# A change to a kernel

A Trainium2 kernel in raw Bass. Each change is traced through the code before it is run; then its result is given, and at the end why.

## The inputs

From the reference program:

~~~python
kernel_name = 'mk_gnn_ffn_d2_gnn_r16_70a71f'
~~~

The reference program's inputs, by name, type and shape:

~~~text
x: float32 [6250, 256]
src: int32 [100000]
dst: int32 [100000]
edge_attr_64: float32 [100000, 64]
L0_gnn_u: float32 [64, 128]
L0_gnn_W1: float32 [448, 512]
L0_gnn_b1: float32 [512]
L0_gnn_W2: float32 [512, 256]
L0_gnn_b2: float32 [256]
L0_ffn_Wr: float32 [256, 8]
L0_ffn_br: float32 [8]
L0_ffn_W1: float32 [8, 256, 512]
L0_ffn_b1: float32 [8, 512]
L0_ffn_W2: float32 [8, 512, 256]
L0_ffn_b2: float32 [8, 256]
L0_ffn_gamma: float32 [256]
L0_ffn_beta: float32 [256]
L1_gnn_W: float32 [256, 256]
L1_ffn_gate_w: float32 [256, 8]
L1_ffn_gate_b: float32 [8]
L1_ffn_w1: float32 [8, 256, 1024]
L1_ffn_b1: float32 [8, 1024]
L1_ffn_w2: float32 [8, 1024, 256]
L1_ffn_b2: float32 [8, 256]
~~~

## The kernel

This version passes the check below. Parts that the changes do not touch are left out, as marked.

~~~python
import concourse.bass as bass
from concourse import mybir
from contextlib import ExitStack
NODES, EDGES, D, DE, DG = 6250, 100000, 256, 64, 128
P = 125
T, ET = NODES // P, EDGES // P
GT = 2
G, N = T // GT, GT * P
EB = 10
B = ET // EB
K = 5
HID0, HID1, HID2 = 512, 512, 1024
E, CAP = 8, 977
SLOTS = 1000
ST = SLOTS // P
HB = B // 2
CB = (4, 12, 8, 8, 8, 20, 12, 8)
CFIRST = tuple(sum(CB[:c]) for c in range(len(CB)))
CLAST = tuple(CFIRST[c] + CB[c] - 1 for c in range(len(CB)))
GA = 14
BR = 128
# ... lines 22 to 28 left out
ND = 5
DB = CFIRST[ND]
CAPS = (2, 3, 2, 2, 2)
RANGES = ((288, (0, 1), 0), (352, (2,), 0), (464, (3,), 0), (304, (4,), 0), (304, (4,), 304))
# ... lines 33 to 39 left out
KS = TB * sum(STEP_TILES[:-1])
# ... lines 41 to 47 left out
NB = NODES + 128
IW = 128 + E
FIRST_OF_RANGE = tuple(min(r for r in range(len(RANGES)) if c in RANGES[r][1]) for c in range(ND))
MADD = tuple((r, c) for r in range(len(RANGES)) for c in RANGES[r][1])
WP = GA // 2
# ... lines 53 to 59 stand in the diff
ZHALF = 7
ROW_PARTS = (slice(0, 120), slice(120, P))
PW = 16 * len(ROW_PARTS)
CT = ET // G
ZSEM = (0, 1, 2, 2, 3, 3, 4, 4)
HW = EB // 2
MEAN, RSTD, PROB = range(D, D + 3)
XW = D + 3
EPS = 1e-5
# ... lines 69 to 73 left out
    def __init__(self, sem=None):
        self.sem, self.base, self.k = sem, 0, 0
    def up(self):
        self.k += 1
        return 1
# ... lines 79 to 81 left out
    per = 0
# ... lines 83 to 85 left out
        per = steps.value() - had
# ... lines 87 to 103 left out
def build(nc, a, out):
    f32, f32r, bf16, i32, u32 = mybir.dt.float32, mybir.dt.float32r, mybir.dt.bfloat16, mybir.dt.int32, mybir.dt.uint32
    ALU, ACT, AX = mybir.AluOpType, mybir.ActivationFunctionType, mybir.AxisListType.X
    ctx = ExitStack()
    with ctx:
        def sb(name, shape, dt=f32):
            return ctx.enter_context(nc.sbuf_tensor(name, shape, dt))
# ... lines 111 to 116 left out
        def dram(name, rows, cols):
            return nc.dram_tensor(name, (rows, cols), f32, kind="Internal").ap()
# ... lines 119 to 124 left out
        tab_kept = dram("tab_kept", BR, 2 * ND * TB + ND)
        sorted_ends = nc.dram_tensor("sorted_ends", (BR, 2, KS), f32, kind="Internal").ap()
        x3_rows = dram("x3_rows", NODES, XW)
        x_area = area("x", [128, T * D])
        x = x_area[0:P, :].rearrange("p (t d) -> p t d", t=T)
        big = area("big", [128, T * D])
        mid = area("mid", [128, 10240])
        hT = area("hT", [128, 2, 8, N])
        xg_area = area("xg", [P, 2 * GT * D])
        xg = xg_area[:, :].rearrange("p (s t d) -> p s t d", s=2, t=GT)
# ... lines 135 to 150 stand in the diff
        ones = ones_all[0:P, :]
        iota_f = sb("lo_iota", [128, 2 * P])
        lo_iota = iota_f[0:P, :]
# ... lines 154 to 175 left out
        mv1 = sb("mv1", [P, T, 2])
        rstd1 = sb("rstd1", [P, T])
# ... lines 178 to 180 left out
        dis = sb("dis", [P, T])
# ... lines 182 to 201 left out
        ps = ctx.enter_context(nc.psum_tensor("ps", [128, 8, 512], f32))
        lo_near, hi_near, one_near = ps[:, 7, 256:256 + BR], ps[0:P, 7, 256 + BR:256 + BR + T], ps[0:P, 7, 256 + BR + T:257 + BR + T]
        def cut(area, rows, at, size):
            return area[0:rows, at:at + size], at + size
        rowb, o = cut(big, P, 0, 2 * EB * P)
        S, o = cut(big, P, o, 2 * EB * P)
# ... lines 208 to 210 left out
        S = S.rearrange("p (s t q) -> p s t q", s=2, t=EB)
# ... lines 212 to 238 left out
        rows2, o = cut(big, BR, 0, NS * GA * RW)
        node_hot, _ = cut(big, BR, o, 2 * GA * BR)
        rows2 = rows2.rearrange("p (s t d) -> p s t d", s=NS, t=GA)
        node_hot = node_hot.rearrange("p (s t q) -> p s t q", s=2, t=GA)
        ohl, o = cut(big, P, o, CT * P)
        ohh, o = cut(big, P, o, CT * T)
# ... lines 245 to 250 stand in the diff
        raw_i = mid[0:100, 7200:9200].bitcast(i32).rearrange("t (k c p) -> t k c p", k=2, c=8)
        raw_f = mid[0:100, 5200:7200].rearrange("t (k c p) -> t k c p", k=2, c=8)
        hits = [mid[0:P, (2 + k) * ET:(3 + k) * ET] for k in range(2)]
        agg = mid[0:BR, 0:TB * DE].rearrange("p (t d) -> p t d", t=TB)
        keep, o = cut(mid, BR, 3200, 2 * GA * NK)
# ... lines 256 to 264 left out
        def over(name, area, at, shape):
            return nc.alloc_sbuf_tensor_at(name, shape, f32r, offset=place[area] + 4 * at)
# ... lines 267 to 271 left out
        wB1_hi = over("wB1_hi", "mid", 4096, [128, 2, 2 * HID1])
        wB2_hi = over("wB2_hi", "mid", 6144, [128, 8, D])
        xB_hi = over("xB_hi", "mid", 8192, [128, 2, 2, N])
        xB_lo = over("xB_lo", "mid", 9192 + 24, [128, 2, 2, N])
        h0_whole = ends[:, 0:2 * 8 * N].rearrange("p (s m n) -> p s m n", s=2, m=8)
        h0_lo = over("h0_lo", "ends", 0, [128, 2, 8, N])
# ... lines 278 to 285 stand in the diff
        accT = big[:, 0:2 * NB].rearrange("p (c n) -> p c n", c=2)
        mg4 = mid[0:P, 0:4 * HW * D].rearrange("p (s t d) -> p s t d", s=4, t=HW)
        onto = mid[0:P, 5120:5120 + 4 * HW * WN].rearrange("p (s t q) -> p s t q", s=4, t=HW)
        adj = over("adj", "mid", 7040, [128, 2, 512])
        node_sel, o = cut(mid, BR, 8064, 2 * 5 * BR // 2)
# ... lines 291 to 294 left out
        for _, c in MADD:
# ... lines 296 to 302 left out
        kept_dst, o = cut(hT_flat, BR, o, KS)
# ... lines 304 to 308 left out
        kept_lo = xTg[:, :, :, :].rearrange("p a c n -> p (a c n)")[:, 0:KS]
        idx4 = idx_a[:, :, :].rearrange("p s (j k) -> p (s j) k", j=2)
        tab_in = ends[:, 2800:2800 + 2 * ND * TB + ND]
# ... lines 312 to 324 stand in the diff
        g50 = xg[:, :, :, :].rearrange("p s t d -> p (s t d)")[:, 0:16 * T].rearrange("p (k t) -> p k t", k=16)
        prob = row3[:, :, PROB - D]
        acc_gate = wk_area[0:P, 0:2 * T * E].rearrange("p (t c e) -> p t c e", t=T, c=2)
        x_gate = yb[:, :, :, :].rearrange("p s t d -> p (s t d)")[:, 0:T * E]
        x_now = xh[:, 0, 0, :]
        xT1 = ends[:, KEPT:KEPT + 2 * P].rearrange("p (c n) -> p c n", c=2)
# ... lines 331 to 334 left out
        mean_part, o = cut(ends, P, o, T * E)
        in_row, o = cut(ends, P, o, T * E)
        tiles_before, o = cut(ends, P, o, T * E)
        expert_hot, o = cut(ends, P, o, T * E // 2)
        assert o <= KEPT
# ... lines 340 to 357 stand in the diff
        xT_lo = over("xT_lo", "x", 4000, [128, 2, 2, N])
        h_whole = x_area[:, 5000:5000 + 8 * N].rearrange("p (m n) -> p m n", m=8)
        w1_hi = [over("w1_hi0", "x", 7000, [128, 2, HID2]), over("w1_hi1", "big", XE, [128, 2, HID2])]
        w2_hi = [over("w2_hi0", "x", 7000 + 2 * HID2, [128, 8, D]), over("w2_hi1", "big", XE + 2 * HID2, [128, 8, D])]
        w1_lo = over("w1_lo", "mid", 0, [128, 2, 2, HID2])
# ... lines 363 to 372 left out
        h_v = h_rows.rearrange("(t p) d -> p t d", p=P)
        hp_v = h_parts[0:NODES, :].rearrange("(t p) d -> p t d", p=P)
        ns_v = [t[0:NODES, :].rearrange("(t p) d -> p t d", p=P) for t in node_sum]
        x3_v = x3_rows.rearrange("(t p) d -> p t d", p=P)
        s_dve, s_pool = sem("dve_steps"), sem("pool_steps")
        s_raw, s_x, s_wA, s_cst, s_wB, s_b2r = sem("raw_ends_in"), sem("x_in"), sem("wA_in"), sem("small_in"), sem("wB_in"), sem("b2rows_in")
# ... lines 379 to 393 left out
        s_v0, s_r0, s_x0 = sem("ln0_var"), sem("ln0_rstd"), sem("ln0_rows")
# ... lines 395 to 399 left out
        s_kept, s_back, s_xhi, s_xlo, s_hBhi, s_hBlo = sem("ends_kept"), sem("ends_back"), sem("xn_hi"), sem("xn_lo"), sem("ffn0_hidden_hi"), sem("ffn0_hidden_lo")
        s_hB, s_hBe, s_oB, s_oBe = sem("ffn0_hidden_in_psum"), sem("ffn0_hidden_in_sbuf"), sem("ffn0_out_in_psum"), sem("ffn0_out_read")
        s_vB, s_rB = sem("lnB_var"), sem("lnB_rstd")
        s_v2, s_r2, s_x2, s_t2, s_t2e = sem("ln2_var"), sem("ln2_rstd"), sem("ln2_rows"), sem("ln2_T_in_psum"), sem("ln2_T_in_sbuf")
        s_hm, s_hrow, s_hw = sem("h_in_psum"), sem("h_in_sbuf"), [sem(f"h_written{i}") for i in range(2)]
# ... lines 405 to 414 left out
        s_hot, s_from = sem("slot_onehots_set"), sem("slot_indices_set")
        s_xe, s_wE = [sem(f"slot_rows_in{i}") for i in range(2)], [sem(f"wE_in{i}") for i in range(2)]
# ... lines 417 to 428 left out
        s_hplo, HPLO = s_h1, 2 * G
        s_endk, ENDK = s_raw, 32
        s_tabs, TABS = s_t1, G
# ... lines 432 to 437 stand in the diff
        s_tp, TP = [s_bA, s_bAset], 1
        QN = E * ST // GT
        QE = ST // GT
# ... lines 441 to 450 left out
        def _(sp):
# ... lines 452 to 499 left out
            sp.dma_start(tab_kept, btab).then_inc(s_kept, 16)
            sp.wait_ge(s_kset, ND * TB)
            sp.dma_start(sorted_ends, kept).then_inc(s_endk, 16)
# ... lines 503 to 506 left out
            for k in range(2):
# ... lines 508 to 512 left out
                with nc.allow_non_contiguous_dma(reason="a bias as a column"):
                    sp.dma_start(bB1[:, 4 * k:4 * k + 4],
# ... lines 515 to 538 stand in the diff
            def load_parts():
                for r in range(len(RANGES)):
# ... lines 541 to 554 left out
                for k in range(K):
                    sp.dma_start(tab[:, s, k], ns_v[k][:, bass.ds(g * GT, GT), :]).then_inc(s_drow[s], 16)
# ... lines 557 to 562 stand in the diff
                    sp.wait_ge(s_mt[k], 16 * EB // K * B)
                in_turns(sp, steps, load_tables, G, 2, 3, 2)
# ... lines 565 to 584 left out
            with nc.allow_non_contiguous_dma(reason="three columns of the experts' rows"):
                for p in ROW_PARTS:
                    sp.dma_start(x3_v[p, :, D:XW], row3[p]).then_inc(s_prob, 16)
            for i in range(2):
                sp.wait_ge(s_rows[i], PW * ((G + 1 - i) // 2))
            for k in range(OUT_COPIES):
                n = slice(k * NODES // OUT_COPIES, (k + 1) * NODES // OUT_COPIES)
                sp.dma_start(out[n, :], x3_rows[n, 0:D]).then_inc(s_base, 16)
# ... lines 593 to 599 left out
                sp.wait_ge(s_sc[s], 16 * GT * QN // 2)
            sp.wait_ge(s_base, 16 * OUT_COPIES)
# ... lines 602 to 607 stand in the diff
                act.dma_start(sorted_z[0][:, j * GA * RW:(j + 1) * GA * RW], z[:, 0:GA * RW]).then_inc(s_zreg[ZSEM[0]], 16)
            def low_column(b):
                c, k, n = chunk_of(b), b % NV, slice(b * EB, (b + 1) * EB)
                if b == CFIRST[c]:
# ... lines 612 to 617 left out
                act.activation(to_row[k], pos[:, n], ACT.Copy).then_inc(s_col, 1)
# ... lines 619 to 624 left out
            with nc.allow_non_contiguous_dma(reason="biases and u[0] as columns"):
                act.dma_start(b1A[:, :], a["L0_gnn_b1"].rearrange("(c p) -> p c", p=128)).then_inc(s_cst, 16)
                act.dma_start(u0[:, :], a["L0_gnn_u"][0:1, :].rearrange("a p -> p a")).then_inc(s_cst, 16)
            act.dma_start(b2A[:, :], row("L0_gnn_b2")).then_inc(s_cst, 16)
            act.dma_start(wr[:, :, :], a["L0_ffn_Wr"].rearrange("(c p) e -> p c e", p=128)).then_inc(s_cst, 16)
            act.dma_start(rt[:, 0, :], a["L0_ffn_br"].rearrange("(a e) -> a e", a=1)).then_inc(s_cst, 16)
            act.dma_start(gamma[:, :], row("L0_ffn_gamma")).then_inc(s_cst, 16)
            act.dma_start(beta[:, :], row("L0_ffn_beta")).then_inc(s_cst, 16)
            act.dma_start(wG[:, :, :], a["L1_gnn_W"].rearrange("(c p) e -> p c e", p=128)).then_inc(s_cst, 16)
            act.dma_start(gw[:, :, :], a["L1_ffn_gate_w"].rearrange("(c p) e -> p c e", p=128)).then_inc(s_cst, 16)
            act.dma_start(gb[:, :], row("L1_ffn_gate_b")).then_inc(s_cst, 16)
            for b in range(NV, XH_AT):
                low_column(b)
# ... lines 638 to 643 stand in the diff
                i_ = act.activation(biasA[:, m:m + 1], ps[:, 5, m:m + 1], ACT.Identity, bias=b1A[:, m:m + 1])
            i_.then_inc(s_bAset, 1)
            act.wait_ge(s_bAset, 1)
            blocks = iter(range(XH_AT, B))
            def T0_copy(g, s):
                act.wait_ge(s_t0, g + 1)
                act.activation(xTg[:, s], ps[:, s, 0:2 * N].rearrange("p (c n) -> p c n", c=2), ACT.Copy).then_inc(s_t0e, 1)
# ... lines 651 to 733 left out
            def x_hi(g, s):
                if not (isinstance(g, int) and g < 2):
                    act.wait_ge(s_hB, g * 4 - 4)
                act.activation(xB_hi[:, s], xnT[:, :, bass.ds(g * N, N)], ACT.Copy).then_inc(s_xhi, 1)
            def T2_copy(g, s):
# ... lines 739 to 751 stand in the diff
                    act.wait_ge(s_hBe, g * 4 + (i + 1))
                    act.activation(h_hi[:, s, 2 * i:2 * i + 2, :], h0_whole[:, s, 2 * i:2 * i + 2, :], ACT.Copy).then_inc(s_hBhi, 1)
                if not (isinstance(g, int) and g < 2):
                    act.wait_ge(s_oB, g - 1)
                for i in range(4):
                    act.wait_ge(s_hB, g * 4 + (i + 1))
# ... lines 758 to 830 left out
            def copy_turn(r, i):
                for m in range(4):
# ... lines 833 to 840 left out
                    hb = r * 16 + i * 4 + m + 2
# ... lines 842 to 853 left out
            def msg_copy(b, s=None):
# ... lines 855 to 859 left out
                act.activation(ms[:, s].rearrange("p (h t) d -> p h (t d)", h=5), ps[0:P, 0:5, :], ACT.Copy).then_inc(s_mcp, 1)
            def acc_gate_copy(g, s=None):
                s = g % 2 if s is None else s
                act.wait_ge(s_accT, ACCT + g + 1)
                act.activation(acc_gate[:, bass.ds(g * GT, GT)], ps[0:P, 2 * s:2 * s + 2, 0:2 * IW].rearrange("p t (c n) -> p t c n", c=2)[:, :, :, 128:IW], ACT.Copy).then_inc(s_l3, 1)
            def gate_copy(g, s=None):
                s = g % 2 if s is None else s
# ... lines 867 to 873 stand in the diff
                act.wait_ge(s_accT, ACCT + 1)
                act.activation(gate_sum, ps[0:P, 5, 0:E], ACT.Copy)
                in_turns(act, Steps(), acc_gate_copy, G, 2, 1, 2)
            with act.Else():
# ... lines 878 to 885 left out
                act.activation(gate_sum, ps[0:P, 5, 0:E], ACT.Copy).then_inc(s_t3e, 1)
# ... lines 887 to 915 left out
            def expert(e, es=None):
                last = isinstance(e, int) and e == E - 1
# ... lines 918 to 938 left out
        def _(pool):
# ... lines 940 to 962 left out
            nc.gpsimd.tensor_scalar(spare[:, :], iota_i[0:P, 0:1], float(NODES), None, ALU.add).then_inc(s_const, 1)
            def put_rows(b, k, c):
# ... lines 965 to 967 left out
                for i in range(EB):
                    nc.gpsimd.indirect_dma_start(sorted_rows[c], bass.IndirectOffsetOnAxis(to_row[k][:, i:i + 1], 0), va[k][:, i, :], None).then_inc(s_put[k], 16)
            def put_blocks(c, first, last):
                with pool.Fori(first // NV, last // NV) as i:
                    for k in range(NV):
                        put_rows(i * NV + k, k, c)
# ... lines 974 to 988 stand in the diff
            nc.gpsimd.tensor_tensor(dis[:, :], deg[:, :], neg_half[:, :], ALU.pow).then_inc(s_pool, steps.up())
            pool.wait_ge(s_pool, steps.value())
            nc.gpsimd.tensor_tensor(dis[:, :], dis[:, :], has[:, :], ALU.mult).then_inc(s_dis, 1)
            def mlp_roots(g, s=None):
                s = g % 2 if s is None else s
                root(s_v1, s_r1, g + 1, rstd1[:, bass.ds(g * GT, GT)], var2[:, s, :])
            in_turns(pool, steps, mlp_roots, G, 0, 3, 2)
            def hidden0_lo(g, s, quarters):
                for i in quarters:
                    m = slice(2 * i, 2 * i + 2)
# ... lines 999 to 1006 stand in the diff
                if not (fixed and g == 0):
                    root(s_vB, s_rB, g, rstd[:, 1 - s, :], var[:, 1 - s, :])
# ... lines 1009 to 1012 left out
                if not (fixed and g == 0):
                    root(s_v2, s_r2, g, rstd2[:, 1 - s, :], var2[:, 1 - s, :])
            hidden0_lo(0, 0, range(4))
            in_turns(pool, steps, ffn0, G, 4, 3, 2)
            root(s_vB, s_rB, G, rstd[:, (G - 1) % 2, :], var[:, (G - 1) % 2, :])
            h_lo_part(G - 3)
# ... lines 1019 to 1029 stand in the diff
                for i in range(HW):
                    nc.gpsimd.indirect_dma_start(mg4[:, s, i, :], None, h_rows, bass.IndirectOffsetOnAxis(idx4[:, s, i:i + 1], 0)).then_inc(s_gk[s], 16)
            def gather(b, s):
# ... lines 1033 to 1036 left out
                for i in range(EB):
                    nc.gpsimd.indirect_dma_start(mg[:, s, i, :], None, h_rows, bass.IndirectOffsetOnAxis(idx_a[:, s, i:i + 1], 0)).then_inc(s_gk[2 * s + i // HW], 16)
# ... lines 1039 to 1050 left out
            def gate_logits(first, last):
# ... lines 1052 to 1057 left out
                def settle():
                    pool.wait_ge(s_pool, steps.value())
# ... lines 1060 to 1068 left out
                nc.gpsimd.tensor_tensor(y, y, a_token(dis[:, n]), ALU.mult).then_inc(s_pool, steps.up())
                nc.gpsimd.tensor_tensor(m, x_gate.rearrange("p (t e) -> p t e", t=T)[:, n, :], m, ALU.subtract).then_inc(s_pool, steps.up())
# ... lines 1071 to 1076 left out
            with pool.If_eq(pool.to_reg(pool.value_load(in_order[0:1, 0:1], min_val=0, max_val=1)), 1):
                in_turns(pool, steps, gather_in_order, NHB, 4, 4, 4)
                for first, last in GATE_BATCHES:
                    gate_logits(first, last)
# ... lines 1081 to 1086 stand in the diff
            for c in range(T // EB):
                pool.wait_ge(s_col64, COL64 + c + 1)
                if c >= 2:
                    pool.wait_ge(s_grk, c)
                nc.gpsimd.tensor_tensor(token_parts[:, c % 2, :, 0, :], hi_hot[:, c % 2],
                                        hi_iota[:, c * EB:(c + 1) * EB].unsqueeze(2).to_broadcast([P, EB, E * ST]), ALU.mult).then_inc(s_tp[1], 1)
            def hidden_lo(q, s):
                if not (isinstance(q, int) and q < 2):
                    pool.wait_ge(s_o5, q - 1)
                for i in range(4):
                    m = slice(2 * i, 2 * i + 2)
                    pool.wait_ge(s_hhi, q * 4 + (i + 1))
                    nc.gpsimd.tensor_tensor(h_lo[:, s, m, :], h_whole[:, m, :], h_hi[:, s, m, :].bitcast(f32), ALU.subtract).then_inc(s_hlo, 1)
            def scatter_results(q, es, j):
# ... lines 1101 to 1111 stand in the diff
                for j in range(QE):
                    q, s = e * QE + j, j % 2
# ... lines 1114 to 1123 left out
            for i in range(2):
                pool.wait_ge(s_rows[i], PW * ((G + 1 - i) // 2))
            pool.wait_ge(s_prob, PW)
# ... lines 1127 to 1138 left out
        def _(dve):
# ... lines 1140 to 1142 left out
            def settle(c=st):
                dve.wait_ge(c.sem, c.value())
# ... lines 1145 to 1250 left out
            def x_stats(b, s=None, c=st):
# ... lines 1252 to 1259 left out
                settle(c)
                v.tensor_copy(mv1[:, bass.ds(tiles, 5), :], mv5[:, :, :]).then_inc(c.sem or s_dve, c.up())
# ... lines 1262 to 1268 stand in the diff
            v.tensor_copy(raw_f, raw_i).then_inc(s_start, 1)
# ... lines 1270 to 1274 left out
            for c in range(ND):
                b_ = EB * CFIRST[FIRST_OF[c]]
                v.tensor_scalar(windows[:, 2 * CFIRST[c]:2 * (CLAST[c] + 1)], dst_f[0:1, b_:b_ + 1].to_broadcast([1, 2 * CB[c]]),
                                float(NB - SPAN[c]), None, ALU.min).then_inc(s_dve, st.up())
            v.tensor_copy(windows[:, HB0:2 * B], dst_f[0:1, HB0 * HW:ET].rearrange("a (b k) -> a b k", k=HW)[:, :, 0:1].rearrange("a b k -> a (b k)")).then_inc(s_sch, 1)
            v.tensor_scalar(bk_ge[0:1, 0:ND * TB], btab[0:1, 0:ND * TB], float(min(CAPS)), None, ALU.is_gt).then_inc(s_dve, st.up())
            settle()
            v.tensor_scalar(bk_ge[0:1, TB:2 * TB], btab[0:1, TB:2 * TB], float(CAPS[1]), None, ALU.is_gt).then_inc(s_dve, st.up())
# ... lines 1283 to 1297 left out
            def count_hot(q, s):
# ... lines 1299 to 1301 left out
                v.tensor_tensor(ohh[:, s], hi_near.unsqueeze(1).to_broadcast([P, CT, T]),
                                hi[:, n].unsqueeze(2).to_broadcast([P, CT, T]), ALU.is_equal).then_inc(s_dve, st.up())
                v.tensor_tensor(ohl[:, s], lo_near[0:P, 0:P].unsqueeze(1).to_broadcast([P, CT, P]),
                                lo[:, n].unsqueeze(2).to_broadcast([P, CT, P]), ALU.is_equal).then_inc(s_csel, 1)
            def ln0_rows(g, s=None):
# ... lines 1307 to 1310 left out
                for t in range(GT):
                    n = bass.ds(g * GT + t, 1)
                    i_ = v.tensor_scalar(xg[:, s, t, :], x[:, n, :].rearrange("p a d -> p (a d)"),
# ... lines 1314 to 1319 stand in the diff
            dve.wait_ge(s_cmm, G)
# ... lines 1321 to 1324 left out
            def sorted_hot(g, s=None, kept=True):
# ... lines 1326 to 1331 left out
                v.tensor_tensor(node_hot[:, s % 2], lo_near.unsqueeze(1).to_broadcast([BR, GA, BR]),
                                rows2[:, s, :, CW:CW + 1].to_broadcast([BR, GA, BR]), ALU.is_equal).then_inc(s_hot2, 1)
# ... lines 1334 to 1472 left out
            def ffn0(g, s=None):
# ... lines 1474 to 1504 left out
                for t in range(GT):
# ... lines 1506 to 1512 stand in the diff
                rows = accT[:, :, bass.ds(word, WN)]
                dve.wait_ge(s_pair, hb + 1)
                if not (isinstance(hb, int) and hb == 0):
                    dve.wait_ge(s_acc, hb)
# ... lines 1517 to 1537 left out
            def select_turn(r, i):
                for m in range(4):
                    for k in range(3 * m, 3 * m + 3):
                        select_edges(r, i * 12 + k + 1, r * TB + k + 1, i)
                    hb = r * 16 + i * 4 + m - 1
# ... lines 1543 to 1617 left out
            def sum_tables(g, s, turn):
                c = unsorted
                dve.wait_ge(s_drow[s], turn * (16 * K) + 16 * (B // 2))
                for k in range(1, K):
                    o_ = acc[:, bass.ds(g * GT, GT), :] if k == K - 1 else yb[:, s]
                    v.tensor_tensor(o_, tab[:, s, 0] if k == 1 else yb[:, s], tab[:, s, k], ALU.add).then_inc(
# ... lines 1624 to 1626 left out
            def gate_constants(c):
                v.memset(in_row, 1.0).then_inc(c.sem, c.up())
                v.memset(tiles_before, 0.0).then_inc(c.sem, c.up())
# ... lines 1630 to 1636 stand in the diff
                settle(c)
                v.memset(in_row.rearrange("p (e t) -> p e t", e=E)[:, :, 0:1], 0.0).then_inc(c.sem, c.up())
            def gate_logits(first, c):
# ... lines 1640 to 1644 left out
                v.tensor_scalar(rstd1[:, n], mv1[:, n, 1:2].rearrange("p t a -> p (t a)"), EPS, None, ALU.add).then_inc(s_v3, 1)
                v.tensor_copy(row3[:, n, 0:1], mv1[:, n, 0:1]).then_inc(c.sem, c.up())
                v.tensor_tensor(y, acc_gate[:, n, 0, :], acc_gate[:, n, 1, :], ALU.add).then_inc(c.sem, c.up())
                settle(c)
                v.tensor_tensor(m, row3[:, n, 0:1].to_broadcast([P, k, E]), gate_sum.unsqueeze(1).to_broadcast([P, k, E]), ALU.mult).then_inc(c.sem, c.up())
                step(y, y, dis[:, n].unsqueeze(2).to_broadcast([P, k, E]), ALU.mult)
                step(m, x_gate.rearrange("p (t e) -> p t e", t=T)[:, n, :], m, ALU.subtract)
                step(l, m, y, ALU.add)
                dve.wait_ge(s_r3, 1)
# ... lines 1654 to 1663 stand in the diff
                for g in range(G):
                    add_sums(g, g % 2)
# ... lines 1666 to 1728 left out
            v.scalar_tensor_tensor(g50[:, 10, :], g50[:, 7, :], -float(P), g50[:, 5, :], ALU.mult, ALU.add).then_inc(s_dve, st.up())
            tt(g50[:, 9, :], g50[:, 9, :], g50[:, 7, :], ALU.add)
            v.scalar_tensor_tensor(g50[:, 11, :], g50[:, 5, :], float(CAP), g50[:, 9, :], ALU.is_lt, ALU.mult).then_inc(s_gate, 1)
            dve.wait_ge(s_gate, 4)
            settle()
            for c in range(T // EB):
                s, n = c % 2, slice(c * EB, (c + 1) * EB)
                if c >= 2:
# ... lines 1737 to 1748 stand in the diff
            ts(slot_none, slot_token, 0.0, float(NODES + 1), ALU.is_equal, ALU.mult)
            v.scalar_tensor_tensor(slot_to, slot_token, -1.0, slot_none, ALU.add, ALU.add).then_inc(s_dve, st.up())
            def split_weights(e, es, k):
                piece = weight_piece(k, w1E[:, es], w2E[:, es])
                dve.wait_ge(s_whi, e * 4 + (k + 1))
                v.tensor_tensor(weight_piece(k, w1_lo[:, es], w2_lo[:, es]), piece, weight_piece(k, w1_hi[es], w2_hi[es]).bitcast(f32),
                                ALU.subtract).then_inc(s_wlo, 1)
            def T5_lo(q, s):
                dve.wait_ge(s_t5hi, q + 1)
                v.tensor_tensor(xT_lo[:, s], ps[:, s, 0:2 * N].rearrange("p (c n) -> p c n", c=2), xT_hi[:, s].bitcast(f32), ALU.subtract).then_inc(s_t5lo, 1)
# ... lines 1759 to 1765 left out
            def expert_out(e, es=None):
                fixed = isinstance(e, int)
                es = e % 2 if es is None else es
                for j in range(QE):
# ... lines 1770 to 1772 left out
                    last = fixed and e == E - 1
# ... lines 1774 to 1783 left out
                    if not (last and j >= QE - 3):
                        _, es3, j3 = of_expert(e, es, j + 3)
# ... lines 1786 to 1820 left out
        def _(pe):
# ... lines 1822 to 1892 left out
            def bucket_sums(g, s=None):
                s = g % NS if s is None else s
                _, pairs = nc.values_load_multi_w_load_instructions(place_words[0:1, bass.ds(g * WP, WP)], engines=[pe.engine], min_val=0, max_val=4096 * 4096 - 1)
# ... lines 1896 to 2034 left out
            def adjacency(r, q, i):
                w, chunks, _ = RANGES[r]
# ... lines 2037 to 2136 left out
            for c in range(T // EB):
                pe.wait_ge(s_hot, c + 1)
# ... lines 2139 to 2145 stand in the diff
                pe.wait_ge(s_xn, q + 1)
                if not (isinstance(q, int) and q < 2):
# ... lines 2148 to 2177 left out
            def expert(e, es=None):
                last = isinstance(e, int) and e == E - 1
# ... lines 2180 to 2212 left out
    return run(nc, [arrays], core_ids=[0]).results[0]["out_0"]
~~~

## The check

Each version is built for the chip and then run in the instruction-level simulator with its race detector on. The run must end, and the outputs must be finite and agree with the reference within bounds. A version can fail by a data race, a semaphore race, a deadlock, NaN or inf, wrong values, a read of memory that it has not written, or a refusal by the build. The simulator fills memory that was never written with NaN and refuses most reads of bytes that still belong to an earlier tile.

## Change 1, to the kernel above

~~~diff
--- before.py
+++ after.py
@@ -53,7 +53,6 @@
 NV = 4
 NS = 4
 FAR = 65536.0
-ROOT_AT = 20
 XH_AT = 30
 A2_AT = 42
 WEIGHTS_AT = 28
@@ -135,16 +134,17 @@
         inv = sb("inv", [BR, TB])
         xh = sb("xh", [P, 2, GT, D])
         xTg = area("xTg", [128, 2, 2, N])
-        yb = sb("yb", [P, 2, GT, D])
-        wk_area = sb("wk", [P, 2 * GT * D])
-        wk = wk_area[:, :].rearrange("p (s t d) -> p s t d", s=2, t=GT)
+        yb_all = sb("yb", [128, 2, GT, D])
+        yb = yb_all[0:P, :, :, :]
+        wk_area = sb("wk", [128, 2 * GT * D])
+        wk = wk_area[0:P, :].rearrange("p (s t d) -> p s t d", s=2, t=GT)
         ends = area("ends", [128, 2 * 8 * N])
         KEPT = 3 * ET
         src_f, dst_f = ends[0:P, 0:ET], ends[0:P, ET:2 * ET]
         not_dst = ends[0:P, 2 * ET:KEPT]
         aT = ends[0:DE, KEPT:KEPT + 2 * N].rearrange("p (s n) -> p s n", s=2)
-        idx_a = sb("idx_a", [P, 2, EB], u32)
-        idx_b = sb("idx_b", [P, 2, EB], u32)
+        idx_all = [sb("idx_a", [128, 2, EB], u32), sb("idx_b", [128, 2, EB], u32)]
+        idx_a, idx_b = (i[0:P, :, :] for i in idx_all)
         ident = sb("ident", [128, 128])
         before = sb("before", [P, P])
         ones_all = sb("ones", [128, P])
@@ -245,6 +245,7 @@
         ohl = ohl.bitcast(bf16).rearrange("p (s t q) -> p s t q", s=2, t=CT)
         ohh = ohh.bitcast(bf16).rearrange("p (s t q) -> p s t q", s=2, t=CT)
         assert max(o, EB * max(CB) * TB) <= 11000
+        root_of, root_step = xg_area[:, 0:T], xg_area[:, T:2 * T]
         hi, lo = mid[0:P, 0:ET], mid[0:P, ET:2 * ET]
         hl_i = mid[0:P, 2 * ET:3 * ET].bitcast(i32)
         hl_w = mid[0:P, 3 * ET:4 * ET]
@@ -278,8 +279,10 @@
         h_hi = over("h_hi", "hT", 0, [128, 2, 8, N])
         wrow = wk[0:1, 0].rearrange("a t d -> a (t d)")[:, 0:2 * P].rearrange("a (k p) -> a k p", k=2)
         b2rows = wk[0:1, 1]
-        h_row = wk_area[:, GT * D:2 * GT * D].rearrange("p (t d) -> p t d", t=GT)
+        h_row = wk_area[0:P, GT * D:2 * GT * D].rearrange("p (t d) -> p t d", t=GT)
         h_part_r = over("h_part_r", "xg", 0, [P, GT, 2, D])
+        h_part_last = over("h_part_last", "mid", GT * 2 * D, [P, GT, 2, D])
+        h_row_last = mid[0:P, 0:GT * D].rearrange("p (t d) -> p t d", t=GT)
         mg = mid[0:P, 0:2 * EB * D].rearrange("p (s t d) -> p s t d", s=2, t=EB)
         ms = mid[0:P, 2 * EB * D:4 * EB * D].rearrange("p (s t d) -> p s t d", s=2, t=EB)
         acc = big[0:P, 0:T * D].rearrange("p (t d) -> p t d", t=T)
@@ -312,13 +315,13 @@
         near = ps[:, 6, 0:500]
         tab = mid[0:P, 0:2 * K * GT * D].rearrange("p (s k t d) -> p s k t d", s=2, k=K, t=GT)
         row3 = xg_area[:, 16 * T:(16 + XW - D) * T].rearrange("p (t c) -> p t c", t=T)
-        lo_hot, o = cut(big, P, 0, EB * P)
+        lo_hot, o = cut(big, P, 0, EB * 128)
         hi_hot, o = cut(big, P, o, EB * E * ST)
         token_parts, o = cut(big, P, o, 2 * EB * E * ST)
         lo_hot = lo_hot.bitcast(bf16).rearrange("p (s t q) -> p s t q", s=2, t=EB)
         hi_hot = hi_hot.bitcast(bf16).rearrange("p (s t q) -> p s t q", s=2, t=EB)
         token_parts = token_parts.bitcast(bf16).rearrange("p (s t k q) -> p s t k q", s=2, t=EB, k=2)
-        slot_token, slot_none, slot_from, slot_to = (wk_area[0:P, k * E * ST:(k + 1) * E * ST] for k in range(4))
+        slot_token, slot_none, slot_from, slot_to = (wk_area[:, k * E * ST:(k + 1) * E * ST] for k in range(4))
         slot_from, slot_to = slot_from.bitcast(u32), slot_to.bitcast(u32)
         gate = big[0:P, 8240:8240 + 10 * T * E].rearrange("p (k q) -> p k q", k=10)
         gate3 = gate.rearrange("p k (t e) -> p k t e", t=T)
@@ -340,18 +343,19 @@
         before_b, o = cut(ends, P, 3300, (P + 1) // 2)
         ones_b, o = cut(ends, P, o, (P + 1) // 2)
         hi_keys, o = cut(ends, P, o, E * ST // 2)
-        lo_keys, o = cut(ends, P, o, (P + 1) // 2)
+        lo_keys, o = cut(ends, P, o, 128 // 2)
         left, o = cut(ends, P, o, E)
         one_up, o = cut(ends, P, o, 1)
         expert_hot = expert_hot.bitcast(bf16)
         before_b, ones_b = before_b.bitcast(bf16)[:, 0:P], ones_b.bitcast(bf16)[:, 0:P]
-        hi_keys, lo_keys = hi_keys.bitcast(bf16), lo_keys.bitcast(bf16)[:, 0:P]
+        hi_keys, lo_keys = hi_keys.bitcast(bf16), lo_keys.bitcast(bf16)
         logit3, sum3, mean3, hot3 = (r.rearrange("p (t e) -> p t e", t=T) for r in (logit, sum_part, mean_part, expert_hot))
-        from_idx = idx_a[:, :, 0:ST]
-        out_idx = idx_b[:, :, 0:ST]
+        from_idx = idx_all[0][:, :, 0:ST]
+        out_idx = idx_all[1][:, :, 0:ST]
         XE = -(-2 * ST * XW // 8) * 8
         assert XE + 2 * HID2 + 8 * D <= 8240
-        xe = big[0:P, 0:2 * ST * XW].rearrange("p (s t d) -> p s t d", s=2, t=ST)
+        xe_all = big[:, 0:2 * ST * XW].rearrange("p (s t d) -> p s t d", s=2, t=ST)
+        xe = xe_all[0:P, :, :, :]
         w1E = mid[:, 0:2 * 2 * HID2].rearrange("p (s c f) -> p s c f", s=2, c=2)
         w2E = mid[:, 4096:4096 + 2 * 8 * D].rearrange("p (s c d) -> p s c d", s=2, c=8)
         h_lo = over("h_lo", "x", 0, [128, 2, 8, N])
@@ -432,6 +436,8 @@
         s_lnb, LNB = s_v0, 1
         s_z, Z1 = s_csel, G
         s_yr, YR = s_hist, 3 * len(CB)
+        s_spare, SPARE = s_back, 16
+        s_hlast, HLAST = [s_cst, s_wA], [160, 64]
         s_m3, M3 = s_pos, len(CB)
         s_gl, GL = s_words, len(CB)
         s_col64, COL64 = s_deg, 1
@@ -515,24 +521,30 @@
                                  a["L0_ffn_b1"][bass.ds(e, 1)].rearrange("a (c p) -> p (a c)", p=128)).then_inc(s_wB, 16)
                 sp.dma_start(b2rows[:, k, :], a["L0_ffn_b2"][bass.ds(e, 1)]).then_inc(s_b2r, 16)
             def store_h(g, s=None):
+                last = isinstance(g, int) and g == G - 1
+                row_, part_ = (h_row_last, h_part_last) if last else (h_row, h_part_r)
                 if isinstance(g, int) and g == G - 2:
                     sp.wait_ge(s_oB, G)
                     sp.dma_start(ends[0:P, 0:KEPT], ends_kept).then_inc(s_back, 16)
+                    sp.dma_start(tab_in, tab_kept).then_inc(s_back, 16)
+                    sp.dma_start(kept_dst, sorted_ends[:, 1, :]).then_inc(s_back, 16)
+                if last:
+                    sp.wait_ge(s_hm, G)
+                    sp.dma_start(kept_lo, sorted_ends[:, 0, :]).then_inc(s_back, 16)
                 sp.wait_ge(s_hplo, HPLO + g + 1)
                 for p in ROW_PARTS:
-                    sp.dma_start(h_v[p, bass.ds(g * GT, GT), :], h_row[p]).then_inc(s_hw[0], 16)
-                    sp.dma_start(hp_v[p, bass.ds(g * GT, GT), :], h_part_r[p, :, :, :].bitcast(f32).rearrange("p t k d -> p t (k d)")).then_inc(s_hw[1], 16)
+                    sp.dma_start(h_v[p, bass.ds(g * GT, GT), :], row_[p]).then_inc(s_hlast[0] if last else s_hw[0], 16)
+                for p in ROW_PARTS:
+                    sp.dma_start(hp_v[p, bass.ds(g * GT, GT), :], part_[p, :, :, :].bitcast(f32).rearrange("p t k d -> p t (k d)")).then_inc(s_hlast[1] if last else s_hw[1], 16)
             in_turns(sp, steps, store_h, G, 2, 3, 2)
-            sp.dma_start(tab_in, tab_kept).then_inc(s_back, 16)
-            sp.dma_start(kept_dst, sorted_ends[:, 1, :]).then_inc(s_back, 16)
-            sp.dma_start(kept_lo, sorted_ends[:, 0, :]).then_inc(s_back, 16)
-            for k in range(2):
-                sp.wait_ge(s_hw[k], PW * G)
+            sp.wait_ge(s_hw[1], PW * (G - 1))
             def load_h(r, h, q, i, slot):
                 if not (isinstance(i, int) and q + 12 * i < 3):
                     sp.wait_ge(s_prod, PROD + q + 12 * i - 2)
                 sp.dma_start(h_in_r[:, slot].bitcast(f32).rearrange("p k d -> p (k d)"), h_parts.rearrange("(b p) d -> b p d", p=BR)[bass.ds(h, 1)].rearrange("a p d -> p (a d)")).then_inc(s_hin[slot], 16)
             def h_turn(r, i):
+                if isinstance(i, int) and (r, i) == (0, 3):
+                    sp.wait_ge(s_hlast[1], HLAST[1] + PW)
                 for k in range(12):
                     q = r * TB + k + 1
                     load_h(r, i * 12 + k + 1, q, i, q % 3)
@@ -557,6 +569,7 @@
             with sp.If_eq(sp.to_reg(sp.value_load(in_order[0:1, 0:1], min_val=0, max_val=1)), 1):
                 load_parts()
             with sp.Else():
+                sp.wait_ge(s_hlast[1], HLAST[1] + PW)
                 sp.wait_ge(s_branch, 1)
                 in_turns(sp, steps, load_dst, B, 2, 2, 2)
                 for k in range(K):
@@ -602,6 +615,7 @@
         @block.scalar
         def _(act):
             steps = Steps()
+            act.dma_start(yb_all[P:128, :, :, :].rearrange("p s t d -> p (s t d)"), a["edge_attr_64"][0:48, :].rearrange("(p r) d -> p (r d)", p=128 - P)).then_inc(s_spare, 16)
             act.wait_ge(s_start, 1)
             act.wait_ge(s_va[0], 16)
             for j in range(CG[0]):
@@ -638,6 +652,8 @@
                 j = b - NV
                 if j < T // EB:
                     act.dma_start(x[:, j * EB:(j + 1) * EB, :], x_in[:, j * EB:(j + 1) * EB, :]).then_inc(s_x, 16)
+            act.wait_ge(s_v0, 1)
+            act.activation(rstd1[:, :], root_of, ACT.Sqrt).then_inc(s_r0, 1)
             act.wait_ge(s_bA, 1)
             act.wait_ge(s_cst, 160)
             for m in range(4):
@@ -739,13 +755,15 @@
                 act.wait_ge(s_t2, g + 1)
                 act.activation(xTg[:, s], ps[:, 0, 0:2 * N].rearrange("p (c n) -> p c n", c=2), ACT.Copy).then_inc(s_t2e, 1)
             def h_copy(g, s):
+                last = isinstance(g, int) and g == G - 1
+                row_, part_ = (h_row_last, h_part_last) if last else (h_row, h_part_r)
                 act.wait_ge(s_hm, g + 1)
-                if not (isinstance(g, int) and g == 0):
+                if not (last or isinstance(g, int) and g == 0):
                     for k in range(2):
                         act.wait_ge(s_hw[k], g * PW)
                 for t in range(GT):
-                    act.activation(h_row[:, t], ps[0:P, 7, t * D:(t + 1) * D], ACT.Copy, scale=dis[:, bass.ds(g * GT + t, 1)])
-                    i_ = act.activation(h_part_r[:, t, 0], ps[0:P, 7, t * D:(t + 1) * D], ACT.Copy, scale=dis[:, bass.ds(g * GT + t, 1)])
+                    act.activation(row_[:, t], ps[0:P, 7, t * D:(t + 1) * D], ACT.Copy, scale=dis[:, bass.ds(g * GT + t, 1)])
+                    i_ = act.activation(part_[:, t, 0], ps[0:P, 7, t * D:(t + 1) * D], ACT.Copy, scale=dis[:, bass.ds(g * GT + t, 1)])
                 i_.then_inc(s_hrow, 1)
             def hidden0(g, s):
                 def hi(i):
@@ -867,7 +885,7 @@
                 act.wait_ge(s_t3, g + 1)
                 act.activation(xTg[:, s], ps[:, 2 + s, 0:2 * N].rearrange("p (c n) -> p c n", c=2), ACT.Copy).then_inc(s_t3e, 1)
             act.wait_ge(s_sched, 1)
-            act.wait_ge(s_back, 64)
+            act.wait_ge(s_back, SPARE + 64)
             with act.If_eq(act.to_reg(act.value_load(in_order[0:1, 0:1], min_val=0, max_val=1)), 1):
                 act.activation(x_now, x[:, 0, :], ACT.Copy).then_inc(s_t3e, 1)
                 in_order_copies()
@@ -974,15 +992,12 @@
             def root(ready, done, n, out_, in_):
                 pool.wait_ge(ready, n)
                 nc.gpsimd.tensor_tensor(out_, in_, neg_half[:, 0:in_.shape[1]], ALU.pow).then_inc(done, 1)
+            pool.wait_ge(s_spare, 16)
             for c in range(len(CB)):
                 pool.wait_ge(s_zreg[ZSEM[c]], 16 * sum(CG[k] for k in range(len(CB)) if ZSEM[k] == ZSEM[c]))
                 if CB[c] == NV:
                     for k in range(NV):
                         put_rows(CFIRST[c] + k, k, c)
-                elif CFIRST[c] < ROOT_AT <= CLAST[c]:
-                    put_blocks(c, CFIRST[c], ROOT_AT)
-                    root(s_v0, s_r0, 1, rstd1[:, :], rstd1[:, :])
-                    put_blocks(c, ROOT_AT, CLAST[c] + 1)
                 else:
                     put_blocks(c, CFIRST[c], CLAST[c] + 1)
             pool.wait_ge(s_deg, 1)
@@ -999,8 +1014,9 @@
                     pool.wait_ge(s_hBhi, g * 4 + (i + 1))
                     nc.gpsimd.tensor_tensor(h0_lo[:, s, m, :], h0_whole[:, s, m, :], h_hi[:, s, m, :].bitcast(f32), ALU.subtract).then_inc(s_hBlo, 1)
             def h_lo_part(g):
+                row_, part_ = (h_row_last, h_part_last) if isinstance(g, int) and g == G - 1 else (h_row, h_part_r)
                 pool.wait_ge(s_hrow, g + 1)
-                nc.gpsimd.tensor_tensor(h_part_r[:, :, 1], h_row, h_part_r[:, :, 0].bitcast(f32), ALU.subtract).then_inc(s_hplo, 1)
+                nc.gpsimd.tensor_tensor(part_[:, :, 1], row_, part_[:, :, 0].bitcast(f32), ALU.subtract).then_inc(s_hplo, 1)
             def ffn0(g, s=None):
                 fixed = isinstance(g, int)
                 s = g % 2 if s is None else s
@@ -1019,11 +1035,13 @@
             root(s_v2, s_r2, G, rstd2[:, (G - 1) % 2, :], var2[:, (G - 1) % 2, :])
             h_lo_part(G - 2)
             h_lo_part(G - 1)
-            for k in range(2):
-                pool.wait_ge(s_hw[k], PW * G)
+            pool.wait_ge(s_hw[0], PW * (G - 1))
+            pool.wait_ge(s_hlast[0], HLAST[0] + PW)
             def gather_in_order(hb, s=None):
                 s = hb % 4 if s is None else s
                 pool.wait_ge(s_idx, hb + 1)
+                if isinstance(hb, int) and hb == 2:
+                    pool.wait_ge(s_hlast[1], HLAST[1] + PW)
                 if not (isinstance(hb, int) and hb < 4):
                     pool.wait_ge(s_pair, hb - 3)
                 pool.nop(nofuse=True)
@@ -1081,6 +1099,7 @@
                 root(s_v3, s_r3, 1, row3[:, GATE_LAST:T, 1:2].rearrange("p t a -> p (t a)"), rstd1[:, GATE_LAST:T])
             with pool.Else():
                 pool.wait_ge(s_fzd, 16 * 8 * K)
+                pool.wait_ge(s_hlast[1], HLAST[1] + PW)
                 gather(0, 0)
                 in_turns(pool, steps, messages, B, 2, 2, 2)
                 root(s_v3, s_r3, 1, row3[:, :, 1:2].rearrange("p t a -> p (t a)"), rstd1[:, :])
@@ -1101,11 +1120,11 @@
                 pool.wait_ge(s_y5, q + 1)
                 pool.nop(nofuse=True)
                 for t in range(GT):
-                    nc.gpsimd.indirect_dma_start(out, bass.IndirectOffsetOnAxis(out_idx[:, es, GT * j + t:GT * j + t + 1], 0), yb[:, j % 2, t, :],
+                    nc.gpsimd.indirect_dma_start(out, bass.IndirectOffsetOnAxis(out_idx[:, es, GT * j + t:GT * j + t + 1], 0), yb_all[:, j % 2, t, :],
                                                  None, bounds_check=NODES - 1, oob_is_err=False).then_inc(s_sc[j % 2], 16)
             def gather_rows(es, j):
                 for t in range(GT * j, GT * (j + 1)):
-                    nc.gpsimd.indirect_dma_start(xe[:, es, t, :], None, x3_rows, bass.IndirectOffsetOnAxis(from_idx[:, es, t:t + 1], 0)).then_inc(s_xe[j % 2], 16)
+                    nc.gpsimd.indirect_dma_start(xe_all[:, es, t, :], None, x3_rows, bass.IndirectOffsetOnAxis(from_idx[:, es, t:t + 1], 0)).then_inc(s_xe[j % 2], 16)
             def expert(e, es=None):
                 fixed = isinstance(e, int)
                 es = e % 2 if es is None else es
@@ -1262,7 +1281,7 @@
                 settle(c)
             dve.wait_ge(s_x, 16 * (T // EB))
             in_turns(dve, st, x_stats, T // 5, 2, 0, 2)
-            v.tensor_scalar(rstd1[:, :], mv1[:, :, 1:2].rearrange("p t a -> p (t a)"), EPS, None, ALU.add).then_inc(s_v0, 1)
+            v.tensor_scalar(root_of, mv1[:, :, 1:2].rearrange("p t a -> p (t a)"), EPS, None, ALU.add).then_inc(s_v0, 1)
             for c in range(4, len(CB)):
                 positions(c)
             dve.wait_ge(s_raw, 32)
@@ -1314,6 +1333,17 @@
                                          mv1[:, n, 0:1].rearrange("p a d -> p (a d)"), rstd1[:, n], ALU.subtract, ALU.mult)
                 i_.then_inc(s_x0, 1)
             dve.wait_ge(s_r0, 1)
+            v.reciprocal(rstd1[:, :], rstd1[:, :]).then_inc(s_dve, st.up())
+            settle()
+            for _ in range(2):
+                v.tensor_tensor(root_step, rstd1[:, :], rstd1[:, :], ALU.mult).then_inc(s_dve, st.up())
+                settle()
+                v.tensor_tensor(root_step, root_step, root_of, ALU.mult).then_inc(s_dve, st.up())
+                settle()
+                v.tensor_scalar(root_step, root_step, -0.5, 1.5, ALU.mult, ALU.add).then_inc(s_dve, st.up())
+                settle()
+                v.tensor_tensor(rstd1[:, :], rstd1[:, :], root_step, ALU.mult).then_inc(s_dve, st.up())
+                settle()
             in_turns(dve, st, ln0_rows, G, 2, 1, 2)
             dve.wait_ge(s_schp, 2)
             v.tensor_scalar(in_order[:, :], ps[0:1, 4, 16:17], bk_ge[0:1, 250:251], float(EDGES), ALU.subtract, ALU.is_equal).then_inc(s_sched, 1)
@@ -1506,7 +1536,15 @@
                     i_ = v.tensor_scalar(xh[:, s, t, :], x[:, bass.ds(g * GT + t, 1), :].rearrange("p a d -> p (a d)"),
                                          mv2[:, s, t, 0:1], rstd2[:, s, t:t + 1], ALU.subtract, ALU.mult)
                 i_.then_inc(s_x2, 1)
+                if fixed and g >= G - 3:
+                    n = 2 * NB // 3
+                    if g == G - 3:
+                        dve.wait_ge(s_hB, 4 * G - 4)
+                        dve.wait_ge(s_xlo, G)
+                        dve.wait_ge(s_xhi, G)
+                    v.memset(big[:, (g - G + 3) * n:(g - G + 4) * n], 0.0).then_inc(s_dve, st.up())
             in_turns(dve, st, ffn0, G, 2, 3, 2)
+            settle()
             def add_window(hb, s):
                 word = dve.value_load(at_words[0:1, bass.ds(hb, 1)], min_val=0, max_val=NODES)
                 word = nc.s_assert_within(word, 0, NODES, skip_runtime_bounds_check_because="a window starts at a node")
@@ -1630,7 +1668,7 @@
                 v.tensor_copy(before_b, before[:, :]).then_inc(c.sem, c.up())
                 v.tensor_copy(ones_b, ones).then_inc(c.sem, c.up())
                 v.tensor_copy(hi_keys, lo_iota[:, 1:1 + E * ST]).then_inc(c.sem, c.up())
-                v.tensor_scalar(lo_keys, lo_iota[:, 0:P], -float(P), None, ALU.add).then_inc(c.sem, c.up())
+                v.tensor_scalar(lo_keys, lo_iota[:, 0:128], -float(P), None, ALU.add).then_inc(c.sem, c.up())
                 v.tensor_scalar(left, e_iota[:, :], -1.0, float(E), ALU.mult, ALU.add).then_inc(c.sem, c.up())
                 v.tensor_scalar(one_up, n_iota[:, 0:1], 1.0, None, ALU.add).then_inc(c.sem, c.up())
                 v.tensor_scalar(tile_end, e_iota[:, :], float(P), None, ALU.mult).then_inc(c.sem, c.up())
@@ -1654,10 +1692,7 @@
                 step(l, l, row3[:, n, 1:2].to_broadcast([P, k, E]), ALU.mult)
                 step(l, l, gb[:, :].unsqueeze(1).to_broadcast([P, k, E]), ALU.add)
             dve.wait_ge(s_dis, 1)
-            dve.wait_ge(s_xlo, G)
-            v.memset(big[:, 0:2 * NB], 0.0).then_inc(s_dve, st.up())
-            settle()
-            dve.wait_ge(s_back, 64)
+            dve.wait_ge(s_back, SPARE + 64)
             with dve.If_eq(dve.to_reg(dve.value_load(in_order[0:1, 0:1], min_val=0, max_val=1)), 1):
                 in_order_sums()
                 gate_constants(sorted_)
@@ -1737,12 +1772,12 @@
                     dve.wait_ge(s_grk, c)
                 v.tensor_tensor(hi_hot[:, s], hi_keys.unsqueeze(1).to_broadcast([P, EB, E * ST]),
                                 g50[:, 11, n].unsqueeze(2).to_broadcast([P, EB, E * ST]), ALU.is_equal).then_inc(s_col64, 1)
-                v.tensor_tensor(lo_hot[:, s], lo_keys.unsqueeze(1).to_broadcast([P, EB, P]),
-                                g50[:, 10, n].unsqueeze(2).to_broadcast([P, EB, P]), ALU.is_equal).then_inc(s_hot, 1)
+                v.tensor_tensor(lo_hot[:, s], lo_keys.unsqueeze(1).to_broadcast([P, EB, 128]),
+                                g50[:, 10, n].unsqueeze(2).to_broadcast([P, EB, 128]), ALU.is_equal).then_inc(s_hot, 1)
             dve.wait_ge(s_grk, T // EB + 1)
-            v.tensor_copy(slot_none, ps[0:P, 4, E * ST:2 * E * ST]).then_inc(s_dve, st.up())
-            settle()
-            v.scalar_tensor_tensor(slot_token, ps[0:P, 4, 0:E * ST], float(P), slot_none, ALU.mult, ALU.add).then_inc(s_dve, st.up())
+            v.tensor_copy(slot_none, ps[:, 4, E * ST:2 * E * ST]).then_inc(s_dve, st.up())
+            settle()
+            v.scalar_tensor_tensor(slot_token, ps[:, 4, 0:E * ST], float(P), slot_none, ALU.mult, ALU.add).then_inc(s_dve, st.up())
             settle()
             ts(slot_from, slot_token, -1.0, 0.0, ALU.add, ALU.max)
             v.tensor_copy(from_idx[:, 0, :], slot_from[:, 0:ST]).then_inc(s_from, 1)
@@ -2139,7 +2174,7 @@
                 for k in range(2):
                     pe.wait_ge(s_tp[k], TP + c + 1)
                 for i in range(EB):
-                    i_ = mm(ps[0:P, 4, 0:2 * E * ST], lo_hot[:, c % 2, i, :], token_parts[:, c % 2, i, :, :].rearrange("p k q -> p (k q)"),
+                    i_ = mm(ps[:, 4, 0:2 * E * ST], lo_hot[:, c % 2, i, :], token_parts[:, c % 2, i, :, :].rearrange("p k q -> p (k q)"),
                             start=(c == 0 and i == 0), stop=(c == T // EB - 1 and i == EB - 1))
                 i_.then_inc(s_grk, 1)
             def T5(q, s):
~~~

### Trace

Step 1. Hunks in order.
- `ROOT_AT` is dropped.
- `yb`, `wk`, `idx_a` and `idx_b` become 128-partition tensors, with 125-row views under the old names.
- `root_of` and `root_step` are columns 0:50 and 50:100 of `xg_area`.
- `h_part_last` (mid, word `GT * 2 * D`) and `h_row_last` (mid 0:512) are new.
- `lo_hot`, `lo_keys`, the slot tables, `from_idx`, `out_idx` and `xe_all` widen to 128.
- `s_spare` aliases `s_back`; `s_hlast` aliases `s_cst` (160) and `s_wA` (64).
- SP `store_h`: the last group uses the new buffers and semaphores, and the restore DMAs move earlier.
- SP waits on `s_hlast[1]` at `(r, i) == (0, 3)` and in its Else.
- ACT loads the spare `yb` rows, takes the square root, and `h_copy` uses the last-group buffers. `s_back` waits rise by 16.
- Pool loses the first root, waits for the spare rows, and picks `h_lo_part` buffers. Its waits before gathers are split.
- Pool scatters and gathers on 128 partitions.
- DVE gains Newton steps, splits the zeroing of `big`, and widens the slot arithmetic. PE widens the matmul of `lo_hot` and `token_parts` to `ps[:, 4, 0:128]`.

Step 2. Spare rows. `yb_all[P:128]` is 3 partitions by 2*2*256 = 1024 words. The source is 48 rows of 64, or 3072 words, split as p=3, r=16: 1024 each. Shapes agree. Pool waits `s_spare` at 16 before its puts, and the other `s_back` increments follow `s_oB >= G`, which needs Pool's own ffn0 work. The total is 16 + 4*16 = 80 = `SPARE + 64`. Consistent.

Step 3. Inverse root. DVE writes `root_of` and increments `s_v0`; ACT waits for 1, takes the Sqrt into `rstd1`, and increments `s_r0`. DVE waits, takes a reciprocal, then runs y*(1.5 - 0.5*a*y*y) twice. Each result has a `settle()` before its reader, as the Trainium skill requires for a same-engine read after write on the Vector engine. `ln0_rows` overwrites `xg` slot 0 only after these reads. ACT issues the x DMAs in its loop before waiting for `s_v0`, so that wait has its producers behind it. Reciprocal after Sqrt is the skill's recommended form. Nothing wrong here.

Step 4. Slot widening. `lo_hot` is 2*10*128 bf16 = 1280 words = `EB * 128`. `hi_hot` takes 640 and `token_parts` 1280, ending at 3200, below 8240. The matmul has 128 stationary columns and 128 outputs in one bank, which is legal. Keys 125 to 127 give 0 to 2; the exact range of `g50[:, 10]` is not printed. If no token matches, `slot_token` is 0, the source row becomes 0 and the destination 6250, above `NODES - 1`, so it is skipped. `lo_iota` views partitions 0:P of a [128, 250] tensor, so 128 columns exist.

Step 5. Zeroing of `big`. n = 12756 // 3 = 4252; the three pieces are 0:4252, 4252:8504 and 8504:12756, the full 2*NB. With tail 3, groups 22, 23 and 24 appear fixed (`in_turns` is left out). At 22, DVE waits for `s_hB >= 96`, `s_xlo >= 25` and `s_xhi >= 25`, so both splits of `xnT` are finished. Whether those counts are reachable at that point depends on left-out lines of ffn0 and PE, and whether other operands lie in `big` is also left out. No failure is visible.

Step 6. Restores in `store_h`. `kept_dst` lands in `hT` after `s_oB >= G`, once PE has consumed the last `h_hi`. `kept_lo` lands in `xTg` after `s_hm >= G`, when PE has read its last `xTg`. Both are ordered.

Step 7. Counts for the h stores. `ROW_PARTS` has two parts, so PW = 32. Groups 0 to 23 put 24*32 on each `s_hw`, matching `PW * (G - 1)`. The ten printed `s_cst` DMAs give 160, then 32 more. `HLAST` 64 for `s_wA` has its producers left out. Reaching `HLAST[1] + PW` requires both last part stores.

Step 8. Who next writes `h_row_last` and `h_part_last`? `h_row_last` is mid words 0:512. `h_part_last` starts at 2*2*256 = 1024 and holds 2*2*256 = 1024 words: 1024:2048. `mg4 = mid[0:P, 0:4 * HW * D]` has four slots of 5*256 = 1280 words: slot 0 is 0:1280, slot 1 is 1280:2560, slot 2 is 2560:3840.

Pool's in-order gathers run with hb=0 first, `s = hb % 4`. hb=0 writes mid 0:1280 and hb=1 writes 1280:2560. Both overlap `h_part_last`: words 1024:1280 in slot 0 and 1280:2048 in slot 1. The third gather, hb=2, is clear of it entirely.

Step 9. Is the part store finished before hb=0? SP's store reads `part_[p, ...]` and signals `s_hlast[1]`. Pool before the gathers waits for `s_hw[0]` and `s_hlast[0]`: all row stores, so the slot 0 overlap with `h_row_last` is safe. The wait for `s_hlast[1]` sits under `if isinstance(hb, int) and hb == 2`, after hb=0 and hb=1 have been issued. So neither is held.

Could an indirect path help? hb=0 also waits for `s_idx >= 1`, whose producer is left out. Any path must observe completion of the part store, which `s_wA` past 64 reports. The diff's waits at `HLAST[1] + PW` are SP's (at turn (0, 3), or Else), and Pool's at hb=2, or Else. SP's turn (0, 3) gates later part loads, not the first index block. `s_hplo`, which the store waits for, precedes its start and says nothing of its end. SP issuing the row stores before the part stores does not help: the Trainium skill says DMAs are not ordered by queue, and only the full semaphore count shows completion.

So the gathers of hb=0 and hb=1 write bytes the part store may still be reading. The Else path waits before `gather(0, 0)` and is clear.

Step 10. Which branch is taken? `in_order` is set when a bucket count equals EDGES; the in-order path is what the drawn inputs are built for, though its deciding data is not printed. If the race struck, `h_parts` for the last groups would hold gathered rows, giving wrong values, but a race detector reports first.

Step 11. Weighing. Steps 2 to 4, 6 and 7 show no printed fault, and step 5 leaves only what its left-out lines hold. Step 9 is an unordered write against a DMA read of the same SBUF words, in slots 0 and 1, with the guard placed two trips late for an offset of 1024. The forecast is a data race on `mid`, between the last part store and the first two in-order gathers.

Verdict before the run: it fails with a data race (chance of passing: 10 in 100).

### Result

The version failed with a data race.

~~~text
RaceCondition: Single-core race (core 0)
WRITE(mid) without proper synchronization with prior op READ(h_part_last_58) that updates wA_in to 80, but this WRITE only waited on wA_in >= 64. Both are SDMA packets (numbered per (queue, engine) ring, over the whole run, in the order their producers registered them): prior is packets on HWDGE queue of SP (qSPDynamicHW) engines 0,1,2,3,4,5,6,7,8,9,10,11,12,13,14 (#311 on engine 0); current is packets on SWDGE queue 0 (qPoolDynamic) engines 4,5,6,7,8 (#804 on engine 0): different DMA queues, and nothing but a waited semaphore orders packets across queues. Remedy: wait the earlier DMA's semaph [cut]
Prior Instruction I-512 :  SP DMACopy out=[dt.float32@h_parts_set+3072000:[[512, 120], [64000, 2], [1, 512]]] in=[dt.float32@h_part_last_58_set:[[1024, 120], [512, 2], [1, 512]]] queue=qSPDynamicHW mode=Copy oob_is_err=True cce_op=AluOpType.bypass single_packet=False ant_dge_precooked=True  update:S[wA_in]+=16
Current Instruction I-9460 :  PL DMACopy out=[dt.float32@mid_set+1024:[[10240, 125], [1, 256]]] in=[dt.float32@h_rows_set:[[256, 6250], [1, 256]], dt.uint32@idx_a_set+4:[[20, 125], [1, 1]], R[Pool_last_index_9458]] queue=qPoolDynamic mode=Copy oob_is_err=True cce_op=AluOpType.bypass single_packet=False ant_dge_precooked=False  update:S[half_block_gathered0]+=16
~~~

## Trying a fix

Step 9 holds: SP's read of `h_part_last` raises `wA_in` from 64 to 80, while Pool's write at `mid` word 1024, trip 0's fifth gather, waited only for 64. Moving the buffer to slot 2, words 2560:3584, fits the existing `hb == 2` guard and keeps the early gathers.

~~~diff
--- before.py
+++ after.py
@@ -282,5 +282,5 @@
         h_row = wk_area[0:P, GT * D:2 * GT * D].rearrange("p (t d) -> p t d", t=GT)
         h_part_r = over("h_part_r", "xg", 0, [P, GT, 2, D])
-        h_part_last = over("h_part_last", "mid", GT * 2 * D, [P, GT, 2, D])
+        h_part_last = over("h_part_last", "mid", 2 * HW * D, [P, GT, 2, D])
         h_row_last = mid[0:P, 0:GT * D].rearrange("p (t d) -> p t d", t=GT)
         mg = mid[0:P, 0:2 * EB * D].rearrange("p (s t d) -> p s t d", s=2, t=EB)
~~~

Trips 0 and 1 write `mid` 0:2560, below the moved buffer. Trip 2 is the first to write its words, after the wait for `HLAST[1] + PW`; the other branch waits before its first gather. The risk is a left-out operand at 2560:3584, though the last copy follows `s_hm >= G`, when the FFN weights there are likely spent. A fault that the race hid could still show, so passing is likely but not certain. Chance of passing: 88 in 100.

The patched version passed the check.

The run confirms that the patched lines pass with the buffer in slot 2; it was not run on a chip. The patch cures the fault: trips 0 and 1 write only `mid` 0:2560, and trip 2 waits for both part stores. It gives up nothing of the change. That the words 2560:3584 were free for the last copy was a guess at left-out lines, marked "likely"; the pass bears it out for this path. The Else path's guard was not tested alone.

## Why change 1 failed

The deciding rule is in the Trainium skill's DMA page: the ordering a kernel author has between two transfers, here SP's and Pool's on different queues, is the completion semaphore, and only the full completion count shows that a transfer has finished. Before the change, every group used `h_part_r`, which lies in `xg`, outside the gathers' slots in `mid`, and Pool waited for `PW * G` on both `s_hw` before any gather. On a chip, gathered node rows could enter `h_parts` for group G-1 and give wrong values; that harm is possible, not run.

The trace in hindsight. Step 9 decided it, on the offsets of step 8. Two slips in step 10: "a bucket count equals EDGES" is false, since the code compares `ps[0:1, 4, 16:17]` minus `bk_ge[0:1, 250:251]` with EDGES; and "`h_parts` for the last groups" is false, since only group G-1 uses `h_part_last`. Its claim about what the inputs are built for was a guess. The result settles it: a gather that waited only for 64 is the in-order one, since Else waits for 96. Step 7's 64 on `s_wA` is settled by the update to 80. Step 5 rested on left-out lines; the patched version has the same zeroing and passes. Step 3 also misstates the skill: for `Rsqrt` its ScalarE page gives VectorE's reciprocal followed by a `Sqrt` ACTIVATE, while the code takes the Sqrt first and the reciprocal after it; this has no part in the failure, since the patched version does the same.

To carry over. When a staging buffer is laid over a ring of gather slots and its completion wait is put at one trip, compute which slots its words cover and check that no earlier trip writes any of those words, unless something else orders that write after the reads of the buffer.
